# A change to a kernel

A Trainium2 kernel in raw Bass. Each change is traced through the code before it is run; then its result is given, and at the end why.

## The inputs

From the reference program:

~~~python
kernel_name = 'mk_recurrent_d2_jaxref_r8_d5fcc0'
~~~

The reference program's inputs, by name, type and shape:

~~~text
L0_attn_x: float32 [8, 256, 128]
L0_attn_W_in: float32 [256, 128]
L0_attn_W_conv: float32 [128, 1, 4]
L0_attn_b_conv: float32 [128]
L0_attn_W_xproj: float32 [32, 128]
L0_attn_W_dt: float32 [128, 128]
L0_attn_b_dt: float32 [128]
L0_attn_A_log: float32 [128, 16]
L0_attn_ln_gamma: float32 [128]
L0_attn_ln_beta: float32 [128]
L0_attn_W_out: float32 [128, 128]
L0_attn_b_out: float32 [128]
L0_ffn_Wr: float32 [128, 8]
L0_ffn_br: float32 [8]
L0_ffn_ln_g: float32 [128]
L0_ffn_ln_b: float32 [128]
L0_ffn_W1: float32 [8, 128, 512]
L0_ffn_b1: float32 [8, 512]
L0_ffn_W2: float32 [8, 512, 128]
L0_ffn_b2: float32 [8, 128]
L1_attn_in_proj_w: float32 [512, 128]
L1_attn_conv_w: float32 [256, 1, 4]
L1_attn_conv_b: float32 [256]
L1_attn_x_proj_w: float32 [192, 64]
L1_attn_dt_proj_w: float32 [256, 16]
L1_attn_dt_proj_b: float32 [256]
L1_attn_A_log: float32 [256, 16]
L1_attn_Dskip: float32 [256]
L1_attn_out_proj_w: float32 [128, 256]
L1_ffn_w_router: float32 [128, 8]
L1_ffn_w_gating: float32 [128, 8]
L1_ffn_w_gate: float32 [8, 128, 512]
L1_ffn_w_up: float32 [8, 128, 512]
L1_ffn_w_down: float32 [8, 512, 128]
~~~

## The kernel

This version passes the check below. Parts that the changes do not touch are left out, as marked.

~~~python
import concourse.bass as bass
from concourse import mybir
from contextlib import ExitStack
F32 = mybir.dt.float32
F32R = mybir.dt.float32r
ALU = mybir.AluOpType
ACT = mybir.ActivationFunctionType
AXX = mybir.AxisListType.X
B, L, D = 8, 256, 128
NB = 2
T = NB * L
PAIRS = B // NB
TT = T // 128
E, FT = 8, 4
UNITS = E * FT
N = 16
KC = 4
J1 = 2
C1 = J1 * N
Y_BANK, OUT_BANK, HID_BANK, DRIVE_BANK, UP_BANK, DX_BANK, HEAD_BANK = 0, 1, 2, 4, 5, 6, 7
# ... lines 21 to 23 left out
ROWS = 4
# ... lines 25 to 34 left out
NT = PAIRS * TT
BLOCK = 256
BLOCKS = (B * L - E) // BLOCK + E
PACK = dict(w1=FT * 128, w2=FT * D, b1=FT, b2=D)
PACK_COLS = sum(PACK.values())
ROUTE = dict(before=128, iota=NT * E, steps=E * E, blocks=BLOCKS * E, lane=1)
PE0 = {1: "xin", 9: "z", 13: "dt", 15: "row"}
# ... lines 42 to 50 stand in the diff
ACT1 = {5: "xn", 7: "xnT", 10: "lexp", 14: "row0", 17: "cwT", 19: "dt0", 22: "row1", 25: "dt1", 27: "ln", 29: "hand xr",
        30: "dec0"}
DVE1 = {1: "stat1", 2: "var1", 4: "xn", 9: "lmax", 11: "soft1", 12: "soft2", 13: "soft3", 21: "rest0", 26: "rest1",
# ... lines 54 to 59 stand in the diff
DECAYS1 = [[c for c in range(2, C1) if FT * e + 3 <= SCAN1[c] <= FT * e + 6] for e in range(E)]
PLACE = [k % SIX for k in range(UNITS - FT)] + [0, 1, 4, 5]
# ... lines 62 to 67 left out
DVE_TAIL_LAST = {27: "y", 29: "yn1 yn2", 31: "yn"}
PE_TAIL_LAST = {28: "y"}
# ... lines 70 to 87 stand in the diff
def cb_before(g):
    earlier = [n for n in range(min(g, PAIRS * N)) if CB_OF[n] == (CB_OF[g] if g < PAIRS * N else g - PAIRS * N)]
    return earlier[-1] if earlier else None
def cb_use(g):
    return CB_OF[:g + 1].count(CB_OF[g])
EARLY = dict(ident=128, vec0=V0_COLS, w_in0=2 * D, w_r0=E, w_dt0=D, w_row0=96, vec1=V1_COLS)
LATER = dict(w_out0=D, w_in1=2 * J1 * 128, w_r1=2 * E, w_row1=J1 * 96, w_out1=J1 * D)
SETUP_DVE = 16
def now(slots, u):
    if isinstance(slots, dict):
        return slots.get(u, "").split()
    return [c for c, at in enumerate(slots) if at == u]
def steps(slots):
    return " ".join(slots.values()).split()
# ... lines 102 to 104 left out
def pair_tail(own, last, s):
    i, u = divmod(s, UNITS)
# ... lines 107 to 113 stand in the diff
    return HID_BANK + STREAM.index(item) % HIDS
def stream_before(item, extras):
    items = [k for k in STREAM if extras or isinstance(k, int)]
    at, bank = STREAM.index(item), stream_bank(item)
    earlier = [k for k in items if stream_bank(k) == bank and STREAM.index(k) < at]
    return earlier[-1] if earlier else None
def up_bank(u):
    return Y_BANK if u >= LATE and u % 2 == 0 else UP_BANK
def up_before(u):
    earlier = [k for k in range(u) if up_bank(k) == up_bank(u)]
    return earlier[-1] if earlier else None
def freed(k, pair):
    earlier = [n for n in range(k) if PLACE[n] == PLACE[k]]
# ... lines 127 to 133 left out
        self.sem, self.per0, self.per1, self.start = sem, per0, per1, start
    def at0(self, i, n):
        return i * self.per0 + n + self.start
    def at1(self, i, n):
        return i * self.per1 + n + self.start + PAIRS * self.per0
class Chain:
    def __init__(self, eng, sem):
        self.eng, self.sem, self.n = eng, sem, 0
# ... lines 142 to 145 left out
def build(nc, x, out, x1, crow, cwrow, sorted_in, sorted_out, w):
    ctx = ExitStack()
    with ctx:
        sb = lambda name, shape, dt=F32: ctx.enter_context(nc.sbuf_tensor(name, shape, dt))
# ... lines 150 to 152 left out
        def sig(name, per0=1, per1=1, start=1):
            signals.append(Signal(ctx.enter_context(nc.semaphore(name)), per0, per1, start))
            return signals[-1]
        bank = [ctx.enter_context(nc.psum_tensor(f"bank{k}", [128, 512], F32)) for k in range(8)]
        brb, bout = sb("brb", [128, E]), sb("bout", [128, D])
        w_dt1 = sb("w_dt1", [64, J1 * 128])
# ... lines 159 to 163 left out
        ident, vec0, vec1, w_in0, w_r0, w_dt0, w_row0 = (part[n] for n in ("ident", "vec0", "vec1", "w_in0", "w_r0", "w_dt0", "w_row0"))
        later, part = parts("later", LATER)
        w_out0, w_in1, w_r1, w_row1 = (part[n] for n in ("w_out0", "w_in1", "w_r1", "w_row1"))
# ... lines 167 to 178 left out
        xt, xn = sb("xt", [128, TT, D]), sb("xn", [128, TT, D])
# ... lines 180 to 194 left out
        xs = sb("xs", [128, J1, T])
        sz = sb("sz", [128, J1, T])
        lg, lexp = sb("lg", [128, 2 * TT, E]), sb("lexp", [128, 2 * TT, E])
        lmax, lsum, linv = sb("lmax", [128, 2 * TT]), sb("lsum", [128, 2 * TT]), sb("linv", [128, 2 * TT])
        cw = sb("cw", [128, TT, E])
        cwT = sb("cwT", [E, T])
        sp_e, sp_u = sb("sp_e", [128, J1, T]), sb("sp_u", [128, J1, T])
        sp_x = sb("sp_x", [128, J1, T])
        sp_l = sp_u
        conv, th = sp_e[:, J1 - 1:, :], sp_x[:, J1 - 1, :]
        rows = sb("rows", [96, J1, T])
# ... lines 206 to 214 left out
        CB = sb("CB", [128, ROWS, 2, T])
# ... lines 216 to 239 left out
        xr, so = sb("xr", [128, TT, D]), sb("so", [128, TT, D])
# ... lines 241 to 260 left out
        blk_down, blk_out_ready = sig("blk_down", start=0), sig("blk_out_ready", start=0)
        wd_in = [sig(f"wd_in{e}", start=0) for e in range(E)]
        wu_in = sig("wu_in", start=0)
        cv_in, cv_step, cv_ready = sig("cv_in", start=0), sig("cv_step", start=0), sig("cv_ready", start=0)
# ... lines 265 to 271 stand in the diff
        cw_in = [sig(f"cw_in{k}", 0, 16 * (E // CWR), 0) for k in range(CWR)]
        var_ready, rstd_ready = sig("var_ready", 0, 1), sig("rstd_ready", 0, 1)
        shift_ready = sig("shift_ready", 0, 1)
        xn_ready = sig("xn_ready")
        head_ps = sig("head_ps", len(BANK0), len(BANK1))
        head_read = sig("head_read", len(BANK0), len(BANK1))
# ... lines 278 to 280 left out
        sp_u_ready, sp_c_ready, sp_x_ready = (sig(n, 1, J1) for n in ("sp_u_ready", "sp_c_ready", "sp_x_ready"))
        sp_l_ready = sig("sp_l_ready")
        xh_ready, xl_ready, xr_ready = sig("xh_ready", 0, 1), sig("xl_ready", 0, 1), sig("xr_ready", 0, 1)
        delta_ready, dx_ready = sig("delta_ready", 1, J1), sig("dx_ready", 1, J1)
        kept_ready = sig("kept_ready", 0, 1)
        drive_ready, decay_ready = sig("drive_ready", N, C1), sig("decay_ready", N, C1)
# ... lines 287 to 290 left out
        yfT_ready, yf_ps, tg_ready, g_ready = sig("yfT_ready", 0, 1), sig("yf_ps", 0, 1), sig("tg_ready"), sig("g_ready", 1, 1, 2)
# ... lines 292 to 296 left out
        def x_tile(q):
            return x_cols[q]
# ... lines 299 to 309 left out
        def by_batch(ap):
            return ap.rearrange("p (b l) -> p b l", b=NB)
# ... lines 312 to 324 stand in the diff
            return ap.rearrange("p (k a) -> p k a", a=1).to_broadcast((128, ap.shape[1], E))
        def col0(name, k=0):
            return vec0[:, V0[name] + k:V0[name] + k + 1]
        def col1(name, k=0):
            return vec1[:, V1[name] + k:V1[name] + k + 1]
        @block.sync
        def _(sp):
# ... lines 332 to 342 left out
            def load_x(j):
                sp.wait_ge(xn_ready.sem, xn_ready.at1(j, 0))
                sp.wait_ge(x_out.sem, x_out.at0(j + 1, 0))
# ... lines 346 to 357 stand in the diff
                    sp.wait_ge(state_used.sem, state_used.at1(j, c - ROWS + 1))
                m, n = c // N, c % N
                for h in range(2):
                    src = crow[j % 2, m, N * h + n:N * h + n + 1, :, :].rearrange("n k t -> n (k t)")
                    dst = CB[64 * h:64 * h + 64, c % ROWS, :, :].rearrange("p k t -> p (k t)")
                    sp.dma_start(dst, src.to_broadcast((64, 2 * T))).then_inc(cb_in[c % ROWS].sem, 16)
            def send_rows(j, layer, m):
# ... lines 365 to 373 stand in the diff
                        sp.wait_ge(scattered[k].sem, scattered[k].at0(0, 16 * PAIRS))
                if b >= 2:
                    sp.wait_ge(blk_turned.sem, blk_turned.at0(0, b - 1))
                src = sorted_in[BLOCK * b:BLOCK * b + BLOCK, :].rearrange("(k p) d -> p k d", p=128)
                sp.dma_start(blk_x[:, b % 2, :, :], src).then_inc(blk_in[b % 2].sem, 16)
            def store_block(b):
                sp.wait_ge(blk_out_ready.sem, blk_out_ready.at0(0, b + 1))
                dst = sorted_out[BLOCK * b:BLOCK * b + BLOCK, :].rearrange("(k p) d -> p k d", p=128)
                sp.dma_start(dst, blk_out[:, b % 2, :, :]).then_inc(blk_out_done[b % 2].sem, 16)
            def load_cw(j, e):
                if j == 0 and e == 0:
# ... lines 385 to 396 stand in the diff
                sp.dma_start(tokens(x1 if layer == 0 else out, i), so_tile(i) if layer == 0 else so[:, :, :]).then_inc(x_out.sem, 16)
            def load_residual(i, layer):
                at = out_ready.at0 if layer == 0 else out_ready.at1
                sp.wait_ge(out_ready.sem, at(i, 0))
                sp.dma_start(xr[:, :, :], tokens(x if layer == 0 else x1, i)).then_inc(r_in.sem, 16)
# ... lines 402 to 411 left out
            sp.dma_start(w_dt1[:, :], w["w_dt1"]).then_inc(late_in.sem, 16)
            sp.dma_start(later[:, :], w["later"]).then_inc(late_in.sem, 16)
            for k in range(KC):
                dst = w_cv[:, k, :] if k < KC - 1 else xw[:, 0, 0:J1 * 128]
                sp.dma_start(dst, w["conv1"][k:k + 1, :].to_broadcast((128, J1 * 128))).then_inc(cv_in.sem, 16)
# ... lines 417 to 419 left out
            for s in range(PAIRS * UNITS):
# ... lines 421 to 426 left out
                for b in now(STORE_AT, s):
# ... lines 428 to 434 stand in the diff
                        send_cw(0)
                    if step in ("row0", "row1"):
# ... lines 437 to 451 stand in the diff
                if s == DOWN_AT[-1] + 6:
                    sp.wait_ge(blk_down.sem, blk_down.at0(0, BLOCKS))
                for e in range(E):
                    if s == (DOWN_AT[-1] + 6 + e if e < 6 else 3 * UNITS + 2 + e):
                        if e == 6:
                            sp.wait_ge(yT_ready.sem, yT_ready.at0(3, 0))
# ... lines 458 to 471 stand in the diff
                        load_x(i + 2)
# ... lines 473 to 492 left out
        def _(dve):
# ... lines 494 to 599 left out
            def form_delta(at, k, m, tiles_, decayed):
                dve.wait_ge(sp_l_ready.sem, at(sp_l_ready, 1))
                dve.wait_ge(sp_x_ready.sem, at(sp_x_ready, tiles_))
                dve.wait_ge(decay_ready.sem, decayed)
                v.tensor_tensor(delta[:, k, :], sp_x[:, m, :], sp_l[:, m, :], ALU.add).then_inc(delta_ready.sem, 1)
# ... lines 605 to 654 left out
            def gated0(i):
                dve.wait_ge(g_ready.sem, g_ready.at0(i, 1))
                dve.wait_ge(s_read.sem, s_read.at0(i, 1))
                for k in range(TT):
                    here = so_tile(i)[:, k, :]
                    last = v.scalar_tensor_tensor(out=here, in0=tg[:, k, :], scalar=hp[:, TT * i + k:TT * i + k + 1], in1=here,
                                                  op0=ALU.mult, op1=ALU.mult)
                last.then_inc(gated.sem, 1)
            def slot0(s):
# ... lines 664 to 674 left out
                for k in now(GATE_AT, s):
# ... lines 676 to 682 stand in the diff
                    tail(i, name)
                if u == LATE - 1:
                    gated0(i)
            def head1(name, j):
                m = tile_of(name)
                if name == "stat1":
# ... lines 689 to 697 left out
                if name == "lmax":
# ... lines 699 to 701 left out
                    v.tensor_tensor(lg[:, :, :], lps, over_e(lmax[:, :]), ALU.subtract).then_inc(head_read.sem, 1)
# ... lines 703 to 707 left out
                if name == "soft2":
                    step(v.tensor_tensor(cw[:, :, :], lexp[:, 0:TT, :], lexp[:, TT:, :], ALU.mult))
                    step(v.tensor_reduce(lsum[:, 0:TT], cw[:, :, :], AXX, ALU.add))
                    step(v.tensor_scalar(lsum[:, 0:TT], lsum[:, 0:TT], 1e-9, None, ALU.add))
                if name == "soft3":
                    step(v.reciprocal(linv[:, 0:TT], lsum[:, 0:TT]))
                    v.tensor_tensor(cw[:, :, :], cw[:, :, :], over_e(linv[:, 0:TT]), ALU.mult).then_inc(choice_ready.sem, 1)
# ... lines 715 to 724 stand in the diff
            def finish_hidden(i, u):
# ... lines 726 to 728 left out
                v.tensor_tensor(hid[:, u % 2, :], sg[:, PLACE[u], :], bank[up_bank(u)][:, :], ALU.mult).then_inc(hid_ready.sem, 1)
            def finish_y(i, m):
# ... lines 731 to 733 left out
                if m == 1:
                    dve.wait_ge(yT_ready.sem, yT_ready.at1(i, 2))
                    dve.wait_ge(yz_ready.sem, yz_ready.at1(i, 1))
# ... lines 737 to 744 stand in the diff
                    if k > 0:
# ... lines 746 to 834 left out
        def _(pool):
# ... lines 836 to 918 left out
            def slot0(s):
                i, u = divmod(s, UNITS)
                for g in now(CH0, s - 1):
# ... lines 922 to 928 stand in the diff
                for b in now(PACK_AT, s):
                    load_pack(b)
                for k in now(GATHER_AT, s):
                    fetch(k)
                for k in now(GATED_AT, s - 1):
                    add_residual(so_tile(k), in0(k))
            def add_residual(tile, at):
                pool.wait_ge(gated.sem, at(gated, 1))
                pool.wait_ge(r_in.sem, at(r_in, 16))
                p.tensor_tensor(tile, tile, xr[:, :, :], ALU.add).then_inc(out_ready.sem, 1)
# ... lines 939 to 1003 left out
        def _(act):
            a = nc.scalar
            step = Chain(act, act_step)
            hb = bank[HEAD_BANK]
# ... lines 1008 to 1010 left out
            def shifted(dst, src, root_, shift_, ready, done):
                act.wait_ge(*ready)
                for k in range(TT):
                    last = a.activation(dst[:, k, :], src[:, k, :], ACT.Identity, bias=shift_[:, k:k + 1], scale=root_[:, k:k + 1])
                last.then_inc(done.sem, 1)
# ... lines 1016 to 1020 left out
            def copy_x(q):
                act.wait_ge(xnT_ps.sem, xnT_ps.at0(0, q + 1))
                a.activation(x_tile(q), bank[HID_BANK + q % 2][:, :], ACT.Copy).then_inc(xnT_read.sem, 1)
            def first_tap(m, col, at_pad, at_delta):
                act.wait_ge(*at_pad)
# ... lines 1026 to 1036 stand in the diff
            def head0(name, j):
                if name == "xin":
                    act.wait_ge(*use0(head_ps, j, "xin"))
                    a.activation(xpad[:, 0, :, KC - 1:], by_batch(hb[:, :]), ACT.Copy).then_inc(head_read.sem, 1)
                    first_tap(0, col0, use0(head_read, j, "xin"), delta_ready.at0(j, 0))
                if name == "th":
                    act.wait_ge(conv_ready.sem, conv_ready.at0(j, 1))
                    act.wait_ge(sp_l_ready.sem, sp_l_ready.at0(j, 0))
# ... lines 1045 to 1058 stand in the diff
                if name == "xn":
                    act.wait_ge(x_in.sem, x_in.at1(j, 16))
                    act.wait_ge(head_ps.sem, head_ps.at1(j, 0))
                    act.wait_ge(shift_ready.sem, shift_ready.at1(j, 1))
                    for k in range(TT):
                        last = a.activation(xn[:, k, :], xt[:, k, :], ACT.Identity, bias=shift[:, k:k + 1], scale=rstd[:, k:k + 1])
                    last.then_inc(xn_ready.sem, 1)
                if name == "xnT":
                    act.wait_ge(*use1(head_ps, j, "xnT"))
                    act.wait_ge(xr_ready.sem, xr_ready.at1(j, 0))
                    act.wait_ge(xl_ready.sem, xl_ready.at1(j, 0))
                    a.activation(XNT, by_batch(hb[:, :]), ACT.Copy).then_inc(head_read.sem, 1)
                if name in ("xs0", "xs1"):
# ... lines 1072 to 1074 left out
                    a.activation(xs[:, m, :], extra_bank(j, f"xi{m}"), ACT.Silu, bias=col1("bconv", m)).then_inc(head_read.sem, 1)
                if name == "xr":
                    act.wait_ge(yT_ready.sem, yT_ready.at1(j, 0 if first_pair(j) else -1))
                    act.wait_ge(xw_ready.sem, xw_ready.at1(j, 0))
                    a.activation(by_batch(XR[:, :]), XNT, ACT.Copy).then_inc(xr_ready.sem, 1)
                if name == "lexp":
                    act.wait_ge(*use1(head_read, j, "logits"))
                    a.activation(lexp[:, 0:TT, :], lg[:, 0:TT, :], ACT.Exp)
                    a.activation(lexp[:, TT:, :], lg[:, TT:, :], ACT.Exp, scale=1.0 / GATE_TEMP).then_inc(lexp_ready.sem, 1)
                if name in ("sz0", "sz1"):
                    act.wait_ge(*use1(head_ps, j, f"z{m}"))
                    act.wait_ge(kept_ready.sem, kept_ready.at1(j, 0))
                    a.activation(sz[:, m, :], extra_bank(j, f"z{m}"), ACT.Silu).then_inc(head_read.sem, 1)
# ... lines 1088 to 1110 stand in the diff
                a.activation(by_batch(XH[:, :]), XNT, ACT.Copy).then_inc(xh_ready.sem, 1)
            def keep(i):
                act.wait_ge(*use1(head_read, i, "xi1"))
                act.wait_ge(s_ps.sem, s_ps.at1(i, 0))
                for m in range(J1):
                    a.activation(xd[:, m, :], xs[:, m, :], ACT.Identity, scale=col1("dskip", m))
                act.wait_ge(*use1(head_read, i, "z1"))
                act.wait_ge(yz_ready.sem, yz_ready.at1(i, 0))
                a.activation(szm[:, :, :], sz[:, :, :], ACT.Copy, scale=0.5).then_inc(kept_ready.sem, 1)
            def exponential(at, c, m, negA, free):
                act.wait_ge(delta_ready.sem, at(delta_ready, m + 1))
# ... lines 1122 to 1149 left out
            def tanh0(i):
# ... lines 1151 to 1153 left out
                for k in range(TT):
                    last = a.activation(tg[:, k, :], got[:, k, :], ACT.Tanh, scale=hp[:, TT * i + k:TT * i + k + 1])
                last.then_inc(tg_ready.sem, 1)
            def slot0(s):
# ... lines 1158 to 1160 left out
                        decay0(g + AHEAD)
                for b in now(TAKE_AT, s):
# ... lines 1163 to 1169 stand in the diff
                for k in now(TANH_AT, s):
                    tanh0(k)
                for e in now(SPLIT_AT, s):
                    split_high(e)
            def silu(i, u):
                act.wait_ge(hid_ps.sem, hid_ps.at1(i, u + 1))
                act.wait_ge(hid_ready.sem, hid_ready.at1(i, freed(u, i)))
                a.activation(sg[:, PLACE[u], :], bank[stream_bank(u)][:, :], ACT.Silu).then_inc(silu_ready.sem, 1)
# ... lines 1178 to 1184 stand in the diff
                if u % FT == 0:
                    if e in EXTRA and i + 1 < PAIRS:
                        head1({"x": "xs", "z": "sz"}[EXTRA[e][0]] + EXTRA[e][-1], i + 1)
                    for f in range(FT):
                        silu(i, u + f)
                    if u > 0 and late:
# ... lines 1191 to 1207 left out
            first_late = lambda u: None
# ... lines 1209 to 1247 left out
        def _(pe):
            t = nc.tensor
            hb = bank[HEAD_BANK]
            def transposes(dst, src, done):
# ... lines 1252 to 1259 stand in the diff
                if q >= 2:
                    pe.wait_ge(xnT_read.sem, xnT_read.at0(0, q - 1))
                transposes(bank[HID_BANK + q % 2], lambda k: x_rows[:, q, k, :], xnT_ps)
            def logits(q):
                pe.wait_ge(xnT_read.sem, xnT_read.at0(0, q + 1))
                for k in range(TT):
                    at = E * (TT * q + k)
                    last = t.matmul(bank[OUT_BANK][:, at:at + E], x_tile(q)[:, 128 * k:128 * k + 128], w_r0[:, :], start=True, stop=True)
                last.then_inc(logits_ps.sem, 1)
            def rank():
                pe.wait_ge(onehot_ready.sem, onehot_ready.at0(0, 1))
                pe.wait_ge(route_in.sem, route_in.at0(0, 16))
                t.matmul(bank[UP_BANK][:, 0:NT * E], r_before, onehot, start=True, stop=True)
                t.matmul(bank[UP_BANK][:, NT * E:2 * NT * E], ones128[:, :], onehot, start=True, stop=True).then_inc(rank_ps.sem, 1)
            def head0(name, j):
# ... lines 1275 to 1287 stand in the diff
                    pe.wait_ge(xnT_read.sem, xnT_read.at0(0, PAIRS))
                if b >= 1:
                    pe.wait_ge(blk_relu.sem, blk_relu.at0(0, FT * (b - 1) + 2))
                for k in range(2):
                    last = t.transpose(bank[HID_BANK][:, 128 * k:128 * k + 128], blk_x[:, b % 2, k, :], ident[:, :])
                last.then_inc(blk_turned.sem, 1)
            def up_block(b):
                pe.wait_ge(blk_xT_ready.sem, blk_xT_ready.at0(0, b + 1))
                pe.wait_ge(pack_in[b % PACKS].sem, pack_in[b % PACKS].at0(0, 16 * (b // PACKS + 1)))
                for f in range(FT):
                    if b >= 1 and f % 2 == 0:
                        pe.wait_ge(blk_relu.sem, blk_relu.at0(0, FT * (b - 1) + f + 2))
                    dst = bank[HID_BANK + f // 2][:, BLOCK * (f % 2):BLOCK * (f % 2) + BLOCK]
                    t.matmul(dst, pack[:, b % PACKS, 128 * f:128 * f + 128], blk_xT[:, b % 2, :], start=True, stop=True).then_inc(blk_up.sem, 1)
            def down_block(b):
# ... lines 1303 to 1305 left out
                else:
                    pe.wait_ge(blk_out_ready.sem, blk_out_ready.at0(0, b))
                for k in range(2):
                    dst = bank[OUT_BANK][:, 128 * k:128 * k + 128]
                    for f in range(FT):
                        at = FT * 128 + D * f
                        t.matmul(dst, blk_h[:, b % 2, f, 128 * k:128 * k + 128], pack[:, b % PACKS, at:at + D], start=(f == 0), stop=False)
# ... lines 1313 to 1325 stand in the diff
            def project(j, name, taps):
                m = int(name[2])
                dst = extra_bank(j, name[:3])
# ... lines 1329 to 1333 left out
            def head1(name, j):
# ... lines 1335 to 1356 left out
                if name in ("z0", "z1"):
                    m = J1 + int(name[-1])
                    t.matmul(by_batch(extra_bank(j, name)), w_in1[:, 128 * m:128 * m + 128], XNT, start=True, stop=True).then_inc(head_ps.sem, 1)
                if name == "logits":
                    for k in range(2 * TT):
                        kind, tile = k // TT, k % TT
                        last = t.matmul(hb[:, E * k:E * k + E], xn_tile(tile),
                                        w_r1[:, E * kind:E * kind + E], start=True, stop=True)
                    last.then_inc(head_ps.sem, 1)
# ... lines 1366 to 1380 stand in the diff
                t.matmul(dst, wh[:, e, ws], XL[:, :], start=False, stop=False)
                return t.matmul(dst, wl[:, e, ws], XH[:, :], start=False, stop=stop)
            def sum_product(g):
# ... lines 1384 to 1387 left out
                t.matmul(bank[Y_BANK][:, :], ident[:, :], product[:, g % RING_Y, :], start=(c == 0), stop=(c == N - 1)).then_inc(summed.sem, 1)
            def gate1(i, u):
# ... lines 1390 to 1395 stand in the diff
                if before is None:
                    pe.wait_ge(silu_ready.sem, silu_ready.at1(i, u + 1 - HIDS))
                elif isinstance(before, int):
                    pe.wait_ge(silu_ready.sem, silu_ready.at1(i, before + 1))
                else:
                    pe.wait_ge(*use1(head_read, i + 1, before))
                three_passes(bank[stream_bank(u)][:, :], e, f, True).then_inc(hid_ps.sem, 1)
            def tail(i, name):
# ... lines 1404 to 1413 left out
                if name == "s":
                    pe.wait_ge(ynT_ready.sem, ynT_ready.at0(i, 1))
                    for k in range(TT):
                        last = t.matmul(tail_bank(i)[:, 128 * k:128 * k + 128], ynT[:, 128 * k:128 * k + 128], w_out0[:, :],
                                        start=True, stop=True)
                    last.then_inc(s_ps.sem, 1)
            def slot0(s):
# ... lines 1421 to 1430 stand in the diff
                    up_block(b)
                for b in now(DOWN_AT, s):
                    down_block(b)
            def transpose_mixture(at, last_read):
                pe.wait_ge(yfT_ready.sem, at(yfT_ready, 1))
                pe.wait_ge(head_read.sem, last_read)
# ... lines 1437 to 1440 left out
            def up1(i, u):
# ... lines 1442 to 1454 left out
                t.matmul(bank[up_bank(u)][:, :], wu[:, e, 128 * f:128 * f + 128], xw[:, e % 2, :], start=True, stop=True).then_inc(up_ps.sem, 1)
# ... lines 1456 to 1462 stand in the diff
                pe.wait_ge(hid_ready.sem, hid_ready.at1(i, u + 1))
                ins = t.matmul(bank[OUT_BANK][:, :], wd[:, u, :], hid[:, u % 2, :], start=(u == 0), stop=(u == UNITS - 1))
                ins.then_inc(down_done.sem, 1)
            def slot1(i, u, head=None, j=None, late=None):
# ... lines 1467 to 1475 stand in the diff
                if u % FT == FT - 1 and u + 1 < UNITS:
                    for k in range(1 if more and (u + 1) // FT in EXTRA else 2):
                        gate1(i, u + 1 + k)
                if u == UNITS - 1 and more:
                    gate1(i + 1, 0)
# ... lines 1481 to 1542 left out
def program(nc, x, out, w):
    x1 = nc.dram_tensor("x1", (B * L, D), F32, kind="Internal").ap()
    crow = nc.dram_tensor("crow", (2, J1, 2 * N, 2, T), F32, kind="Internal").ap()
    cwrow = nc.dram_tensor("cwrow", (2, E, T), F32, kind="Internal").ap()
    sorted_in = nc.dram_tensor("sorted_in", (BLOCKS * BLOCK, D), F32, kind="Internal").ap()
    sorted_out = nc.dram_tensor("sorted_out", (BLOCKS * BLOCK, D), F32, kind="Internal").ap()
# ... lines 1549 to 1600 left out
    for name, (shape, dt) in CONSTS.items():
# ... lines 1602 to 1608 left out
~~~

## The check

Each version is built for the chip and then run in the instruction-level simulator with its race detector on. The run must end, and the outputs must be finite and agree with the reference within bounds. A version can fail by a data race, a semaphore race, a deadlock, NaN or inf, wrong values, a read of memory that it has not written, or a refusal by the build. The simulator fills memory that was never written with NaN and refuses most reads of bytes that still belong to an earlier tile. The race detector takes semaphore waits and drains, with what follows from them, as order. Queue order serves between TensorE's matmuls and transposes, except in the row-tile case below; on another engine it does not order a compute instruction's write after an earlier compute instruction's read, whatever the distance. It also counts as data races, when nothing orders them, two engines on one PSUM bank and 32-partition quadrant, reads included; two matmuls from different row tiles of one tiling mode into one bank and quadrant; and two Pool instructions in which different Q7 cores both read or both write the same 16 partitions, the cores being counted from each operand's start partition. A wait on an engine's compute instruction covers its earlier compute instructions. Most reads of SBUF or PSUM bytes last written under another tensor's name are refused, padding included.

## Change 1, to the kernel above

~~~diff
--- before.py
+++ after.py
@@ -42,9 +42,13 @@
 ACT0 = {2: "xin", 8: "th", 14: "dt", 16: "row", 19: "ln"}
 DVE0 = {4: "tap1", 5: "tap2", 6: "tap3", 9: "xs", 11: "zx", 17: "rest", 21: "delta"}
 POOL0 = {18: "less"}
-HEAD1 = {6: "stat1", 7: "var1", 9: "xn", 11: "xnT", 12: "logits", 13: "lmax", 14: "lexp xi0 xs0",
-         16: "row0", 17: "soft1 xi1 xs1", 19: "soft2", 20: "soft3", 21: "cwT", 22: "dt0", 23: "z0 sz0 rest0",
-         24: "row1 less0", 25: "z1 sz1", 26: "dt1", 27: "rest1", 28: "less1", 29: "ln xr", 30: "del0", 31: "dec0"}
+PE10 = {4: "xnT", 7: "logits xi0", 8: "xi1", 9: "z0", 10: "z1", 13: "row0", 14: "row1", 16: "dt0", 17: "dt1", 18: "cwT"}
+ACT10 = {3: "xn", 5: "xnT", 9: "lexp", 11: "xs0 xs1 sz0 sz1", 14: "row0", 15: "row1", 17: "dt0", 18: "dt1", 19: "cwT", 20: "hand",
+         22: "ln", 28: "xr", 29: "dec0"}
+DVE10 = {0: "stat1", 1: "var1", 2: "xn", 8: "lmax", 11: "soft1", 12: "soft2", 13: "soft3", 19: "rest0", 20: "rest1",
+         22: "low", 25: "del0"}
+POOL10 = {1: "var1", 20: "less0", 21: "less1"}
+BANK_OF10 = dict(xnT=7, logits=7, xi0=2, xi1=3, z0=1, z1=7, row0=2, row1=3, dt0=1, dt1=7, cwT=2)
 EXTRA = {3: "xi0", 4: "xi1", 5: "z0", 6: "z1"}
 PE1 = {6: "xnT", 8: "logits", 9: "xi0a", 10: "xi0b", 13: "row0 xi1a", 14: "xi1b", 15: "cwT", 17: "dt0", 18: "z0",
        21: "row1", 22: "z1", 23: "dt1"}
@@ -54,6 +58,7 @@
         29: "del0", 30: "low"}
 POOL1 = {2: "var1", 21: "less0", 27: "less1"}
 XW_SLOT = 30
+FIRST_GATES = [125, 127]
 CH0 = [UNITS * i + (2 * c if i < PAIRS - 1 else int(1.5 * c)) for i in range(PAIRS) for c in range(N)]
 CHUNKS1 = [c if c < 8 else c - 1 for c in range(C1)]
 SCAN1 = [at + 1 for at in CHUNKS1]
@@ -70,18 +75,18 @@
 POOL_TAIL_LAST = {29: "yn2"}
 DVE_LATE0 = {1: "ynT", 3: "s"}
 PE_LATE0 = {0: "yn", 2: "s"}
-SCATTER_AT = list(range(NT))
-UP_AT = [22 + 4 * b for b in range(BLOCKS)]
+SCATTER_AT = [k // 4 for k in range(NT)]
+UP_AT = [12 + 4 * b for b in range(BLOCKS)]
 TURN_AT, TURN_IN_AT = [at - 2 for at in UP_AT], [at - 1 for at in UP_AT]
 RELU_AT, DOWN_AT, TAKE_AT = ([at + lag for at in UP_AT] for lag in (1, 3, 4))
 PACK_AT, LOAD_AT, STORE_AT = ([at + lag for at in UP_AT] for lag in (-6, -5, 6))
 PACKS = 3
 SPLIT_AT = [30 + 8 * e for e in range(E)]
 SPLIT_LOW_AT = [at + 3 for at in SPLIT_AT]
-GATHER_AT = [86, 91, 95, 112]
-TANH_AT = [91, 95, 99, 116]
-GATE_AT = [92, 96, 109, 118]
-GATED_AT = [92, 96, 109]
+GATHER_AT = [76, 84, 92, 112]
+TANH_AT = [81, 89, 98, 117]
+GATE_AT = [83, 91, 101, 119]
+GATED_AT = [84, 92, 109]
 AHEAD = 4
 CB_RING = 6
 CB_OF = [g % CB_RING if g < 9 * CB_RING else (0, 1, 2, 3, 5)[(g - 9 * CB_RING) % 5] for g in range(PAIRS * N)]
@@ -107,7 +112,10 @@
     found = [(i, name) for name in now(last, u)] if i == PAIRS - 1 else []
     return ([(i - 1, name) for name in now(own, u + UNITS)] if i > 0 else []) + found
 BANK0 = "xin z dt row".split()
-BANK1 = [s for s in steps(HEAD1) if s in "xnT xi0 xi1 logits z0 z1 cwT row0 dt0 row1 dt1".split()]
+BANK1 = "xnT logits xi0 row0 xi1 cwT dt0 z0 row1 z1 dt1".split()
+BANK10 = list(BANK_OF10)
+def bank_order(j):
+    return BANK10 if j == 0 else BANK1
 STREAM = [item for e in range(E) for item in ([EXTRA[e]] if e in EXTRA else []) + list(range(FT * e, FT * e + FT))]
 assert len(STREAM) % HIDS == 0
 def stream_bank(item):
@@ -265,7 +273,7 @@
         setup_act, setup_dve = sig("setup_act", start=0), sig("setup_dve", start=0)
         dve_step, pool_step, act_step = (ctx.enter_context(nc.semaphore(n)) for n in ("dve_step", "pool_step", "act_step"))
         x_in, r_in, x_out = sig("x_in", 0, 16, 0), sig("r_in", 16, 16, 0), sig("x_out", 16, 16, 0)
-        rows_out = sig("rows_out", 32, 32 * J1)
+        rows_out = [sig("rows_out0", 32, 32), sig("rows_out1", 0, 32)]
         cb_in = [sig(f"cb_in{k}", 0, 32 * (C1 // ROWS), 0) for k in range(ROWS)]
         cb0_in = [sig(f"cb0_in{k}", start=0) for k in range(CB_RING)]
         cw_out = sig("cw_out", 0, 16)
@@ -312,13 +320,15 @@
         def use0(signal, j, step):
             return signal.sem, signal.at0(j, BANK0.index(step) + 1)
         def use1(signal, j, step):
-            return signal.sem, signal.at1(j, BANK1.index(step) + 1)
+            return signal.sem, signal.at1(j, bank_order(j).index(step) + 1)
         def in0(i):
             return lambda signal, n: signal.at0(i, n)
         def in1(i):
             return lambda signal, n: signal.at1(i, n)
         def extra_bank(j, name):
-            return bank[HEAD_BANK if first_pair(j) else stream_bank(name)][:, :]
+            return bank[BANK_OF10[name] if first_pair(j) else stream_bank(name)][:, :]
+        def head_bank(j, name):
+            return bank[BANK_OF10[name] if first_pair(j) else HEAD_BANK]
         def first_pair(j):
             return isinstance(j, int) and j == 0
         def over_e(ap):
@@ -346,12 +356,14 @@
                 sp.dma_start(xt[:, :, :], tokens(x1, j)).then_inc(x_in.sem, 16)
             def load_cb0(g):
                 if g % N == 0:
-                    sp.wait_ge(rows_out.sem, rows_out.at0(g // N, 32))
+                    sp.wait_ge(rows_out[0].sem, rows_out[0].at0(g // N, 32))
                 if cb_before(g) is not None:
                     sp.wait_ge(state_used.sem, state_used.at0(0, cb_before(g) + 1))
                 src = crow[(g // N) % 2, 0, g % N:g % N + 1, :, :].rearrange("n k t -> n (k t)")
                 sp.dma_start(cb_pair(g).rearrange("p k t -> p (k t)"), src.to_broadcast((128, 2 * T))).then_inc(cb0_in[CB_OF[g]].sem, 16)
             def load_cb1(j, c):
+                if c % N == 0:
+                    sp.wait_ge(rows_out[c // N].sem, rows_out[c // N].at1(j, 32))
                 if j == 0 and c < ROWS:
                     sp.wait_ge(state_used.sem, state_used.at0(0, cb_before(PAIRS * N + c) + 1))
                 else:
@@ -365,9 +377,7 @@
                 sp.wait_ge(*(use0(head_read, j, "row") if layer == 0 else use1(head_read, j, f"row{m}")))
                 count = N if layer == 0 else 2 * N
                 for k, at in enumerate((0, 64)):
-                    sp.dma_start(crow[j % 2, m, 0:count, k, :], rows[at:at + count, m, :]).then_inc(rows_out.sem, 16)
-                if layer == 1:
-                    sp.wait_ge(rows_out.sem, rows_out.at1(j, 32 * (m + 1)))
+                    sp.dma_start(crow[j % 2, m, 0:count, k, :], rows[at:at + count, m, :]).then_inc(rows_out[m].sem, 16)
             def load_block(b):
                 if b == 0:
                     for k in range(TT):
@@ -385,12 +395,13 @@
                     sp.wait_ge(state_used.sem, state_used.at0(0, max(g for g in range(PAIRS * N) if CB_OF[g] == ROWS) + 1))
                 if j > 0 or e >= CWR:
                     sp.wait_ge(xw_ready.sem, xw_ready.at1(j, e - CWR + 1))
+                if e == 0:
+                    sp.wait_ge(cw_out.sem, cw_out.at1(j, 16))
                 src = cwrow[j % 2, e:e + 1, :].to_broadcast((128, T))
                 sp.dma_start(cwb[:, e % CWR, :], src).then_inc(cw_in[e % CWR].sem, 16)
             def send_cw(j):
                 sp.wait_ge(*use1(head_read, j, "cwT"))
                 sp.dma_start(cwrow[j % 2, :, :], cwT[:, :]).then_inc(cw_out.sem, 16)
-                sp.wait_ge(cw_out.sem, cw_out.at1(j, 16))
             def send_out(i, layer):
                 at = out_ready.at0 if layer == 0 else out_ready.at1
                 sp.wait_ge(out_ready.sem, at(i, 1))
@@ -428,7 +439,7 @@
                     store_block(b)
                 for e in now(SPLIT_AT, s + 10):
                     load_gate(e)
-                for step in now(HEAD1 if i == PAIRS - 1 else ACT0, u):
+                for step in now(ACT10 if i == PAIRS - 1 else ACT0, u):
                     if step == "row":
                         send_rows(i + 1, 0, 0)
                     if step == "cwT":
@@ -437,15 +448,15 @@
                         send_rows(0, 1, int(step[3]))
                 if s == UP_AT[-1] + 2:
                     load_residual(0, 0)
-                for j in now(GATE_AT[:PAIRS - 1], s - 2):
+                for j in now(GATED_AT, s - 3):
                     send_out(j, 0)
                     load_residual(j + 1, 0)
-                if s == GATE_AT[0] + 4:
+                if s == GATED_AT[0] + 5:
                     load_x(0)
                 for e in range(2, E):
                     if s == UNITS + 16 + e:
                         load_wu(e)
-                if s == GATE_AT[1] + 6:
+                if s == GATED_AT[1] + 8:
                     sp.wait_ge(x_out.sem, x_out.at0(2, 0))
                     load_wu(0)
                     load_wu(1)
@@ -458,14 +469,13 @@
                         load_wd(e)
             for i in range(PAIRS):
                 last = i == PAIRS - 1
-                if i == 0:
-                    load_x(1)
-                    load_cw(0, 0)
-                else:
+                if i > 0:
                     load_cw(i, 1)
                 for c in range(ROWS):
                     load_cb1(i, c)
                 if i == 0:
+                    load_cw(0, 0)
+                    load_x(1)
                     load_cw(0, 1)
                 for u in range(UNITS):
                     if u == LATE + 1 and i + 2 < PAIRS:
@@ -676,7 +686,7 @@
                     gate0(k)
                 for k in now(GATED_AT, s):
                     gated0(k)
-                for name in now(HEAD1 if i == PAIRS - 1 else DVE0, u):
+                for name in now(DVE10 if i == PAIRS - 1 else DVE0, u):
                     (head1 if i == PAIRS - 1 else head0)(name, 0 if i == PAIRS - 1 else i + 1)
             def late0(i, u):
                 for name in now(DVE_LATE0, u):
@@ -715,10 +725,9 @@
                 if name in ("rest0", "rest1"):
                     rounding(m, sp_u_ready.at1(j, m + 1))
                 if name == "low":
-                    if not first_pair(j):
-                        low1(j)
+                    low1(j)
                 if name == "del0":
-                    form_delta(lambda signal, n: signal.at1(j, n), 0, 0, J1, decay_ready.at1(j, 0 if first_pair(j) else -N))
+                    form_delta(lambda signal, n: signal.at1(j, n), 0, 0, J1, decay_ready.at0(PAIRS - 1, 0) if first_pair(j) else decay_ready.at1(j, -N))
             def low1(i):
                 dve.wait_ge(xh_ready.sem, xh_ready.at1(i, 1))
                 v.tensor_tensor(by_batch(XL[:, :]), XNT, by_batch(XH[:, :].bitcast(F32)), ALU.subtract).then_inc(xl_ready.sem, 1)
@@ -737,8 +746,6 @@
                     v.tensor_tensor(yT[:, 1, :], yT[:, 1, :], szm[:, 1, :], ALU.mult).then_inc(yz_ready.sem, 1)
             def slot1(i, u, head=None, j=None, late=None):
                 at = in1(i)
-                if u == 0 and late is first_late:
-                    low1(i)
                 if late:
                     late(u)
                 for k, c in enumerate(now(CHUNKS1, u - 1)):
@@ -922,7 +929,7 @@
                     multiply0(g)
                 for k, name in pair_tail(POOL_TAIL, POOL_TAIL_LAST, s):
                     root(veps_t[:, :], rstd_t[:, :], tvar_ready.at0(k, 1), tvar_ready, trstd_ready)
-                for name in now(HEAD1 if i == PAIRS - 1 else POOL0, u):
+                for name in now(POOL10 if i == PAIRS - 1 else POOL0, u):
                     (head1 if i == PAIRS - 1 else head0)(name, 0 if i == PAIRS - 1 else i + 1)
                 for k in now(SCATTER_AT, s):
                     scatter(k)
@@ -1026,11 +1033,11 @@
                 act.wait_ge(delta_ready.sem, at_delta)
                 a.activation(by_batch(conv[:, m, :]), xpad[:, m, :, 0:L], ACT.Identity, bias=col("bconv", m),
                              scale=col("conv", KC * m)).then_inc(tap_ready.sem, 1)
-            def softplus(m, bdt, at_x, at_delta, at_l):
+            def softplus(src, m, bdt, at_x, at_delta, at_l):
                 act.wait_ge(sp_x_ready.sem, at_x)
                 act.wait_ge(delta_ready.sem, at_delta)
-                step(a.activation(sp_e[:, m, :], hb[:, :], ACT.Abs, bias=bdt))
-                a.activation(sp_x[:, m, :], hb[:, :], ACT.Relu, bias=bdt).then_inc(head_read.sem, 1)
+                step(a.activation(sp_e[:, m, :], src[:, :], ACT.Abs, bias=bdt))
+                a.activation(sp_x[:, m, :], src[:, :], ACT.Relu, bias=bdt).then_inc(head_read.sem, 1)
                 step(a.activation(sp_e[:, m, :], sp_e[:, m, :], ACT.Exp, scale=-1.0))
                 act.wait_ge(sp_l_ready.sem, at_l)
                 a.activation(sp_u[:, m, :], sp_e[:, m, :], ACT.Copy, bias=1.0).then_inc(sp_u_ready.sem, 1)
@@ -1045,14 +1052,14 @@
                     a.activation(th[:, :], conv[:, 0, :], ACT.Tanh).then_inc(th_ready.sem, 1)
                 if name == "dt":
                     act.wait_ge(*use0(head_ps, j, "dt"))
-                    softplus(0, col0("bdt"), sp_x_ready.at0(j, 0), delta_ready.at0(j, 0), sp_l_ready.at0(j, 0))
+                    softplus(hb, 0, col0("bdt"), sp_x_ready.at0(j, 0), delta_ready.at0(j, 0), sp_l_ready.at0(j, 0))
                 if name == "ln":
                     act.wait_ge(sp_c_ready.sem, sp_c_ready.at0(j, 1))
                     a.activation(sp_l[:, 0, :], sp_u[:, 0, :], ACT.Ln).then_inc(sp_l_ready.sem, 1)
                     a.activation(warm[:, :], ones[:, :], ACT.Exp)
                 if name == "row":
                     act.wait_ge(*use0(head_ps, j, "row"))
-                    act.wait_ge(rows_out.sem, rows_out.at0(j, 0))
+                    act.wait_ge(rows_out[0].sem, rows_out[0].at0(j, 0))
                     a.activation(rows[:, 0, :], hb[0:96, :], ACT.Copy).then_inc(head_read.sem, 1)
             def head1(name, j):
                 m = tile_of(name)
@@ -1088,23 +1095,23 @@
                 if name == "cwT":
                     act.wait_ge(*use1(head_ps, j, "cwT"))
                     act.wait_ge(cw_out.sem, cw_out.at1(j, 0))
-                    a.activation(cwT[:, :], hb[0:E, :], ACT.Copy).then_inc(head_read.sem, 1)
+                    a.activation(cwT[:, :], head_bank(j, "cwT")[0:E, :], ACT.Copy).then_inc(head_read.sem, 1)
                 if name in ("row0", "row1"):
                     act.wait_ge(*use1(head_ps, j, name))
-                    act.wait_ge(rows_out.sem, rows_out.at1(j, 0))
-                    a.activation(rows[:, m, :], hb[0:96, :], ACT.Copy).then_inc(head_read.sem, 1)
+                    act.wait_ge(rows_out[m].sem, rows_out[m].at1(j, 0))
+                    a.activation(rows[:, m, :], head_bank(j, name)[0:96, :], ACT.Copy).then_inc(head_read.sem, 1)
                 if name == "ln":
                     act.wait_ge(sp_c_ready.sem, sp_c_ready.at1(j, J1))
                     a.activation(sp_l[:, :, :], sp_u[:, :, :], ACT.Ln).then_inc(sp_l_ready.sem, 1)
                     a.activation(warm[:, :], ones[:, :], ACT.Exp)
-                if name == "hand" and not first_pair(j):
+                if name == "hand":
                     hand_over1(j)
                 if name == "dec0":
                     for c in range(2):
                         form_decay(j, c)
                 if name in ("dt0", "dt1"):
                     act.wait_ge(*use1(head_ps, j, name))
-                    softplus(m, col1("bdt", m), sp_x_ready.at1(j, 0), delta_ready.at1(j, 0), sp_l_ready.at1(j, 0))
+                    softplus(head_bank(j, name), m, col1("bdt", m), sp_x_ready.at1(j, 0), delta_ready.at1(j, 0), sp_l_ready.at1(j, 0))
             def hand_over1(i):
                 act.wait_ge(*use1(head_read, i, "xnT"))
                 act.wait_ge(hid_ps.sem, hid_ps.at1(i, 0))
@@ -1163,7 +1170,7 @@
                     take_out(b)
                 for b in now(RELU_AT, s):
                     relu(b)
-                for name in now(HEAD1 if i == PAIRS - 1 else ACT0, u):
+                for name in now(ACT10 if i == PAIRS - 1 else ACT0, u):
                     (head1 if i == PAIRS - 1 else head0)(name, 0 if i == PAIRS - 1 else i + 1)
                 for b in now(TURN_IN_AT, s):
                     turn_in(b)
@@ -1178,7 +1185,6 @@
             def slot1(i, u, head=None, j=None, late=None):
                 e = u // FT
                 if u == 0 and late is first_late:
-                    hand_over1(i)
                     act.wait_ge(g_ready.sem, g_ready.at0(PAIRS, 0))
                 if u == 0 and late:
                     late(u)
@@ -1252,8 +1258,7 @@
                 for k in range(TT):
                     last = t.transpose(dst[:, 128 * k:128 * k + 128], src(k), ident[:, :])
                 last.then_inc(done.sem, 1)
-            def head_product(rows, weights, rhs):
-                dst = hb[0:rows, :] if len(rhs.shape) == 2 else by_batch(hb[0:rows, :])
+            def head_product(dst, weights, rhs):
                 t.matmul(dst, weights, rhs, start=True, stop=True).then_inc(head_ps.sem, 1)
             def turn(q):
                 pe.wait_ge(xn_ready.sem, xn_ready.at0(0, q + 1))
@@ -1275,13 +1280,13 @@
                 pe.wait_ge(head_read.sem, head_read.at0(j, BANK0.index(name)))
                 if name == "xin":
                     pe.wait_ge(xnT_read.sem, xnT_read.at0(0, j + 1))
-                    head_product(128, w_in0[:, 0:D], x_tile(j))
+                    head_product(hb[:, :], w_in0[:, 0:D], x_tile(j))
                 if name == "z":
-                    head_product(128, w_in0[:, D:2 * D], x_tile(j))
+                    head_product(hb[:, :], w_in0[:, D:2 * D], x_tile(j))
                 if name == "dt":
-                    head_product(128, w_dt0[:, :], xs[:, 1, :])
+                    head_product(hb[:, :], w_dt0[:, :], xs[:, 1, :])
                 if name == "row":
-                    head_product(96, w_row0[:, :], xs[:, 1, :])
+                    head_product(hb[0:96, :], w_row0[:, :], xs[:, 1, :])
             def turn_block(b):
                 pe.wait_ge(blk_in[b % 2].sem, blk_in[b % 2].at0(0, 16 * (b // 2 + 1)))
                 if b == 0:
@@ -1313,13 +1318,18 @@
                     last = t.matmul(dst, top_row[:, :], pack[:, b % PACKS, PACK_COLS - D:PACK_COLS], start=False, stop=True)
                 last.then_inc(blk_down.sem, 1)
             def head_free(j, name):
-                at = BANK1.index(name)
-                if not first_pair(j):
-                    at = max([BANK1.index(k) + 1 for k in BANK1[:at] if k not in EXTRA.values()], default=0)
-                pe.wait_ge(head_read.sem, head_read.at1(j, at))
+                order = bank_order(j)
+                earlier = order[:order.index(name)]
+                if first_pair(j):
+                    same = [k for k in earlier if BANK_OF10[k] == BANK_OF10[name]]
+                else:
+                    same = [k for k in earlier if k not in EXTRA.values()]
+                pe.wait_ge(head_read.sem, head_read.at1(j, order.index(same[-1]) + 1 if same else 0))
             def extra_free(j, name):
                 if first_pair(j):
                     head_free(j, name)
+                    if BANK_OF10[name] == OUT_BANK:
+                        pe.wait_ge(blk_out_ready.sem, blk_out_ready.at0(0, BLOCKS))
                     return
                 before = stream_before(name, True)
                 pe.wait_ge(silu_ready.sem, silu_ready.at1(j - 1, before + 1))
@@ -1366,15 +1376,15 @@
                 if name == "cwT":
                     pe.wait_ge(choice_ready.sem, choice_ready.at1(j, 1))
                     for k in range(TT):
-                        last = t.transpose(hb[0:E, 128 * k:128 * k + 128], cw[:, k, :], ident[:, :])
+                        last = t.transpose(head_bank(j, name)[0:E, 128 * k:128 * k + 128], cw[:, k, :], ident[:, :])
                     last.then_inc(head_ps.sem, 1)
                 m = int(name[-1]) if name[-1] in "01" else 0
                 if name in ("row0", "row1"):
                     pe.wait_ge(*use1(head_read, j, f"xi{m}"))
-                    head_product(96, w_row1[:, 96 * m:96 * m + 96], xs[:, m, :])
+                    head_product(head_bank(j, name)[0:96, :], w_row1[:, 96 * m:96 * m + 96], xs[:, m, :])
                 if name in ("dt0", "dt1"):
                     pe.wait_ge(*use1(head_read, j, f"row{m}"))
-                    head_product(128, w_dt1[32:64, 128 * m:128 * m + 128], rows[32:64, m, :])
+                    head_product(head_bank(j, name)[:, :], w_dt1[32:64, 128 * m:128 * m + 128], rows[32:64, m, :])
             def three_passes(dst, e, f, stop):
                 ws = slice(128 * f, 128 * f + 128)
                 t.matmul(dst, wh[:, e, ws], XH[:, :], start=True, stop=False)
@@ -1390,6 +1400,8 @@
                 e, f = u // FT, u % FT
                 if u == 0:
                     pe.wait_ge(xl_ready.sem, xl_ready.at1(i, 1))
+                    if first_pair(i):
+                        pe.wait_ge(*use1(head_read, 0, "cwT"))
                 if f == 0:
                     pe.wait_ge(wl_ready.sem, wl_ready.at0(0, e + 1))
                 before = stream_before(u, i + 1 < PAIRS)
@@ -1421,10 +1433,12 @@
                 i, u = divmod(s, UNITS)
                 for g in now(CH0, s - SUM_LAG0):
                     sum_product(g)
-                for name in now(HEAD1 if i == PAIRS - 1 else PE0, u):
+                for name in now(PE10 if i == PAIRS - 1 else PE0, u):
                     (head1 if i == PAIRS - 1 else head0)(name, 0 if i == PAIRS - 1 else i + 1)
                 for k, name in pair_tail(PE_TAIL, PE_TAIL_LAST, s):
                     tail(k, name)
+                if s in FIRST_GATES:
+                    gate1(0, FIRST_GATES.index(s))
                 for b in now(TURN_AT, s):
                     turn_block(b)
                 for b in now(UP_AT, s):
@@ -1456,7 +1470,7 @@
             def down1(i, u):
                 if u == 0:
                     if i == 0:
-                        pe.wait_ge(blk_out_ready.sem, blk_out_ready.at0(0, BLOCKS))
+                        pe.wait_ge(head_read.sem, head_read.at1(1, 0))
                     pe.wait_ge(yfT_ready.sem, yfT_ready.at1(i, 0))
                 if u % FT == 0:
                     pe.wait_ge(wd_in[u // FT].sem, wd_in[u // FT].at0(0, 16))
@@ -1467,9 +1481,6 @@
                 if u == 0 and late:
                     late(u)
                 more = i + 1 < PAIRS
-                if u == 0 and first_pair(i):
-                    gate1(i, 0)
-                    gate1(i, 1)
                 if u % FT == 0:
                     for k in range(1 if more and u // FT in EXTRA else 2, FT):
                         gate1(i, u + k)
~~~

### Trace

1. Hunks in order.
 - `HEAD1` is replaced by per-engine tables `PE10`, `ACT10`, `DVE10`, `POOL10` and the bank map `BANK_OF10` (banks 1, 2, 3, 7). `FIRST_GATES` = 125, 127.
 - `SCATTER_AT` puts four scatters in a slot. `UP_AT` starts at 12. Gather, tanh, gate and gated slots move.
 - `BANK1` is written out; `bank_order` is added.
 - `rows_out` becomes two semaphores. `use1`, `extra_bank`, `head_bank` follow.
 - SP: `load_cb1` and `load_cw` take the waits that left `send_rows` and `send_cw`; `send_out`, `load_x(0)`, `load_wu` and the pair-0 loads move.
 - DVE: `low` for pair 0 moves into layer 0's last pair, and `del0` moves within it.
 - ACT: `hand` likewise; `softplus`, `cwT`, `row` take a bank.
 - PE: `head_free`, `extra_free`, `head_product`, `gate1`, `down1` change.

2. Does the literal `BANK1` match the old order? Filtering old `HEAD1` gives xnT, logits, xi0, row0, xi1, cwT, dt0, z0, row1, z1, dt1. The literal is the same. The new `head_free` for later pairs takes the last non-extra entry, index+1, which equals the old `max`.

3. `BANK10` order must equal the increments. PE10 issues xnT, logits, xi0, xi1, z0, z1, row0, row1, dt0, dt1, cwT, the dict's order. `head_read` gets: xnT (ACT 5), logits (DVE `lmax` 8), xs0 xs1 sz0 sz1 (ACT 11), row0 14, row1 15, dt0 17, dt1 18, cwT 19. Could ACT's third increment overtake DVE's second? `lexp` at ACT 9 waits `use1(head_read, j, "logits")`, count 2, before xs0. PE logits waits count 1 through bank 7. The order is fixed, so no semaphore race.

4. Banks for pair 0.
 - xnT in 7: `same` empty, waits `at1(0, 0)`, all layer-0 head reads.
 - logits in 7 waits 1. z1 in 7 waits 2. dt1 in 7 waits 6.
 - xi0 in 2 and xi1 in 3 wait only `at1(0, 0)`. Last users of banks 2 and 3 are the blocks' relu reads. `down_block(14)` at slot 71 reads every `blk_h` of that block, so PE should already have waited for those relus; that wait is in left-out lines, but the operand dependency exists in the passing code too.
 - z0 in 1 waits `blk_out_ready` for all 15 blocks. dt0 in 1 waits z0's read, 5.
 - row0 in 2 waits 3, row1 in 3 waits 4, cwT in 2 waits row0's 7.
 dt uses weights at partitions 32 to 63, another row tile. The Trainium skill's PSUM page says different row tiles of one tiling mode must not meet in one bank and quadrant without synchronization. Here bank 1 is separated from z0 by the read of z0, and from `down1` by `head_read.at1(1, 0)`, all 11 reads. That closes it. Which call leads each step to `head_free` is left out.

5. First gates. `gate1(0, 0)` at 125 writes bank 2, `gate1(0, 1)` at 127 bank 3. The first waits `xl_ready`, 1, and head_read count 11, covering cwT (2) and row1 (3). `xl_ready` comes from DVE slot 118, which waits `xh_ready` from ACT slot 116. Forward in time, so no cycle. The gates removed from `slot1` are exactly these two; in `slot1` u = 0 the loop still begins at 2. SiLU of them stays behind `g_ready.at0(PAIRS, 0)`, still present.

6. `rows_out`. Layer 0 adds 32 for each of four pairs to `rows_out[0]`: 128 plus start 1. `load_cb1(0, 0)` waits 161, reached by `send_rows(0, 1, 0)`. `load_cb1(0, 16)` waits `rows_out[1]` at 33. Can a later pair's DMAs fill the count? ACT's `row{m}` for j+1 waits `at1(j+1, 0)` = `at1(j, 32)` before the SP send, so increments do not mix. The old semaphore carried both m, with SP blocking; the split makes removal of that block sound. Both sends precede every load of that pair on SP. The `rows` tile is rewritten only after the same count.

7. `cw_out`: `load_cw(j, 0)` waits `at1(j, 16)` and later e follow it on SP. The old code blocked inside `send_cw`, and loading before sending would have been stale there, so sending comes first and no deadlock arises.

8. SP reorder. `load_x(1)` now follows `load_cb1(0, 0..3)` and `load_cw(0, 0)`. Those wait for layer-0 state uses, finished without x of pair 1. No cycle.

9. Blocks: BLOCKS = 7 + 8 = 15. UP 12..68, DOWN to 71, TAKE 72, STORE 74, first gather 76. Old: 78, 84, 86, the same distances at the end. Scatters occupy slots 0..3; `load_block(0)` at slot 7 waits all of them. First pack load at 6 follows them on Pool. `wd` loads start at 77 behind `blk_down` 15.

10. Output path, pair 0: fetch 76, tanh 81, gate 83, gated 84, Pool add 85, `send_out` 87, `load_x(0)` 89. Pair 1: 84, 89, 91, 92, 93, 95, `load_wu(0)` at 100 behind `x_out.at0(2, 0)`. Pair 2: 92, 98, 101, 109, 110, 112. Pair 3: 112, 117, 119, then `gated0` at LATE-1. `stat1` at 96 finds x requested at 89. No step waits on a later slot.

11. Head pipeline, slots within pair 3: var1 1 on DVE and Pool, DVE xn 2, ACT xn 3, PE xnT 4, ACT 5, logits 7, lmax 8, lexp 9, soft 11 to 13, cwT 18. dt0 17, rest0 19, less0 20, less1 21, ln 22, del0 25, dec0 29. No backward edge.

12. `del0` relaxes its wait from `decay_ready.at1(0, 0)` to `at0(3, 0)`. Could layer 0's decays still read `delta[:, 0, :]`? `form_delta` also waits `sp_l_ready` from ACT `ln` at slot 22. The last decay is issued by ACT four chunks ahead: chunk 11 sits at int(16.5) = 16, so around slot 17. It precedes `ln`, and a wait on an engine's compute instruction covers its earlier compute instructions. Closed.

13. Could the earlier writes of XH, XL, `sz`, `got` or `xs` hit memory shared with layer 0? `hand_over1` moves from after all of layer 0's slots to slot 20, and `sz` from 23/25 to 11. Their placement and some waits are in left-out lines; nothing printed shows an overlap. The same holds for `tail_bank`, whose definition is not printed.

14. Operands: new ACT reads come from PSUM banks into SBUF, fp32; PE writes PSUM. Both legal. `bank_order(j)` compares Python ints, as `load_cb1` does. One semaphore more.

15. No printed line fails. The riskiest new access is `gate1(0, 0)` into bank 2 at slot 125, closed by the wait on cwT's `head_read` count 11. The residual doubt is hidden aliasing under XH/XL and the gathers, which would show as a data race. The forecast is a pass.

Verdict before the run: it passes the check (chance of passing: 73 in 100).

### Result

The version passed the check. It also gave the right result on a Trainium2 chip.

## Why change 1 passed

A near version failed with a semaphore race:

~~~text
SemaphoreRace: SP (I-328) waits for semaphore $175 rows_out >= 161, which can be met by SP (I-312) (incremented it to 145), SP (I-313) (incremented it to 161) and also by SP (I-317) (incremented it to 177), SP (I-318) (incremented it to 193): on hardware the wait may pass after either.
~~~

From that version to this one (the hunks that bear on the fault; one other is left out):

~~~diff
--- before.py
+++ after.py
@@ -274,5 +274,5 @@
         dve_step, pool_step, act_step = (ctx.enter_context(nc.semaphore(n)) for n in ("dve_step", "pool_step", "act_step"))
         x_in, r_in, x_out = sig("x_in", 0, 16, 0), sig("r_in", 16, 16, 0), sig("x_out", 16, 16, 0)
-        rows_out = sig("rows_out", 32, 32 * J1)
+        rows_out = [sig("rows_out0", 32, 32), sig("rows_out1", 0, 32)]
         cb_in = [sig(f"cb_in{k}", 0, 32 * (C1 // ROWS), 0) for k in range(ROWS)]
         cb0_in = [sig(f"cb0_in{k}", start=0) for k in range(CB_RING)]
@@ -357,5 +357,5 @@
             def load_cb0(g):
                 if g % N == 0:
-                    sp.wait_ge(rows_out.sem, rows_out.at0(g // N, 32))
+                    sp.wait_ge(rows_out[0].sem, rows_out[0].at0(g // N, 32))
                 if cb_before(g) is not None:
                     sp.wait_ge(state_used.sem, state_used.at0(0, cb_before(g) + 1))
@@ -364,5 +364,5 @@
             def load_cb1(j, c):
                 if c % N == 0:
-                    sp.wait_ge(rows_out.sem, rows_out.at1(j, 32 * (c // N + 1)))
+                    sp.wait_ge(rows_out[c // N].sem, rows_out[c // N].at1(j, 32))
                 if j == 0 and c < ROWS:
                     sp.wait_ge(state_used.sem, state_used.at0(0, cb_before(PAIRS * N + c) + 1))
@@ -378,5 +378,5 @@
                 count = N if layer == 0 else 2 * N
                 for k, at in enumerate((0, 64)):
-                    sp.dma_start(crow[j % 2, m, 0:count, k, :], rows[at:at + count, m, :]).then_inc(rows_out.sem, 16)
+                    sp.dma_start(crow[j % 2, m, 0:count, k, :], rows[at:at + count, m, :]).then_inc(rows_out[m].sem, 16)
             def load_block(b):
                 if b == 0:
@@ -1060,5 +1060,5 @@
                 if name == "row":
                     act.wait_ge(*use0(head_ps, j, "row"))
-                    act.wait_ge(rows_out.sem, rows_out.at0(j, 0))
+                    act.wait_ge(rows_out[0].sem, rows_out[0].at0(j, 0))
                     a.activation(rows[:, 0, :], hb[0:96, :], ACT.Copy).then_inc(head_read.sem, 1)
             def head1(name, j):
@@ -1099,5 +1099,5 @@
                 if name in ("row0", "row1"):
                     act.wait_ge(*use1(head_ps, j, name))
-                    act.wait_ge(rows_out.sem, rows_out.at1(j, 0))
+                    act.wait_ge(rows_out[m].sem, rows_out[m].at1(j, 0))
                     a.activation(rows[:, m, :], head_bank(j, name)[0:96, :], ACT.Copy).then_inc(head_read.sem, 1)
                 if name == "ln":
~~~

The easiest place to break was the removal of SP's wait after each layer-1 row send. That wait kept `row0`'s two DMAs complete before `row1`'s were issued.

The near version had moved the wait into `load_cb1` but kept one `rows_out`. The four sends then stood in flight together: SP (I-312) and (I-313) raise the count to 145 and 161, likely `row0`'s, and (I-317) and (I-318) raise it to 177 and 193, likely `row1`'s. I-328 waits for 161, which is `at1(0, 32)` = 32 + 1 + 128, so `row1`'s increments could stand in for `row0`'s. A `crow` load could then read `row0`'s part before it had landed.

This version sends with `.then_inc(rows_out[m].sem, 16)` and waits `rows_out[c // N]`. The waits for pair 0 are 161 on the first semaphore and 33 on the second, and only that half's two DMAs supply the last 32. A later pair cannot add early, because ACT's `row{m}` waits `rows_out[m].at1(j, 0)` before the send's source exists.

The rule comes from the message; the Trainium skill's DMA page gives the same hazard for two DMAs that share one semaphore. The near version has no chip run shown.

The trace in hindsight. The forecast was right. Step 6 decided it: it saw that SP's blocking wait had protected the shared semaphore, that the split replaces it, and that ACT's wait keeps pairs apart. Steps 4, 6, 12 and 13 rest partly on left-out lines: the relu waits before the banks are reused, the position of later pairs' sends, the decay slots, and the placement of XH and XL. On the doubt of step 13, neither the checker nor the chip run showed a fault from an overlap. Step 15 named the `gate1(0, 0)` write into bank 2 as the riskiest access, while the near run shows that the row semaphore was at least as delicate; step 6 had closed it.

To carry over. When a blocking wait between two groups of DMAs on one semaphore is moved later, check whether both groups can now be in flight and whether the second's increments can meet the wait meant for the first.
